# A change to a kernel

A Trainium2 kernel in raw Bass. Each change is traced through the code before it is run; then its result is given, and at the end why.

## The inputs

From the reference program:

~~~python
kernel_name = 'mk_conv_preact_d2_conv_nchw64_r2_238195'
~~~

The reference program's inputs, by name, type and shape:

~~~text
x: float32 [4, 32, 128, 128]
L0_conv_W_in: float32 [255, 32]
L0_conv_W_dw: float32 [85, 1, 3, 3]
L0_conv_fft_weight: float32 [85, 1, 1, 8, 5]
L0_conv_W_out: float32 [32, 85]
L1_conv_W_in: float32 [255, 32]
L1_conv_W_dw: float32 [85, 1, 3, 3]
L1_conv_fft_weight: float32 [85, 1, 1, 8, 5]
L1_conv_W_out: float32 [32, 85]
~~~

## The kernel

This version passes the check below. Parts that the changes do not touch are left out, as marked.

~~~python
from contextlib import ExitStack
import numpy as np
import concourse.bass as bass
import concourse.mybir as mybir
F32 = mybir.dt.float32
F16 = mybir.dt.float16
I32 = mybir.dt.int32
ALU = mybir.AluOpType
ACT = mybir.ActivationFunctionType
AX = mybir.AxisListType
LAYERS = 2
B, C, H, W = 4, 32, 128, 128
HID = 85
P = 8
Q = 4
BW = W // Q
TH, TW = 16, 8
PIX = TH * TW
STRIPS = BW // TW
TPS = H // TH
TPI = STRIPS * TPS
LT = B * TPI
TILES = LAYERS * LT
ALL = LAYERS * B * STRIPS
SC = (H + 2) * TW
SW = H * TW
IW = H * BW
GC = Q * HID
XS = 16.0
WS = 32.0
BS = 256.0
US = 1 / 128
SS = XS * WS
# ... lines 34 to 42 stand in the diff
HELD = 3
YS = 3
PAIRS, GROUPS_OF_TILES = TILES // PAIR, TILES // GROUP
SPECTRA = (0, 0, 1)
KH = P * (P // 2 + 1)
A, BB, T = range(3)
KINDS = 3
GROUPS = [((HI, 0, HI), (HI, 1, HI)),
          ((HI, 0, LO), (HI, 1, LO)),
          ((LO, 0, HI), (LO, 1, HI)),
          ((HI, -1, HI), (HI, -1, LO))]
PASSES = [(A, -1), (A, 0), (A, 1), (BB, -1), (BB, 0), (BB, 1), (T, -1)]
# ... lines 55 to 61 left out
THIRDS = [(k, q) for q in range(Q) for k in range(3)]
THIRDS_BY_ACT = {0: THIRDS[0:1], 2: THIRDS[1:2], 3: THIRDS[2:3], 4: THIRDS[3:4]}
SPECTRA_BY_ACT = [(0, 0), (1, 0)]
SPECTRA_BY_POOL = [(k, q) for k in range(3) for q in range(Q) if (k, q) not in SPECTRA_BY_ACT]
ROW_STEPS = (0, 0, 0, 1, 1, 1, 2, 2, 3, 3)
PIECES = ((0, 72), (72, H))
FIRST_LOADS = [[(PAIRS_HI[0:2] + PAIRS_HI[4:6] + PAIRS_HI[8:9], PAIRS_LO[0::2], THIRDS[0:4]),
                (PAIRS_HI[2:4] + PAIRS_HI[6:8] + PAIRS_HI[9:12], PAIRS_LO[1::2], THIRDS[4:9]), ([], [], THIRDS[9:12])],
               [(PAIRS_HI[i::2], PAIRS_LO[i::2], THIRDS[i::2]) for i in range(2)]]
FIRST_SPECTRA = [[(0, 0), (0, 1), (0, 2), (2, 0), (2, 1)], [(1, 0), (1, 1), (1, 2), (1, 3), (0, 3), (2, 2), (2, 3)]]
STATS = [(0, 0), (0, 1), (0, 2), (1, 0), (0, 3), (1, 1), (1, 2), (1, 3)]
JOINED = 2
# ... lines 74 to 80 stand in the diff
    with ctx:
        def sb(name, shape, dt=F32):
            return ctx.enter_context(nc.sbuf_tensor(name, shape, dt))
        def sem(name):
            return ctx.enter_context(nc.semaphore(name))
        x = sb("x", [128, B, H, BW])
        edge1 = sb("edge1", [128, B, 2, H])
        xn = sb("xn", [128, H, TW + 2])
        parts = [sb(f"parts{i}", [128, 2, 3, SC], F16) for i in range(2)]
        stack = [sb(f"stack{i}", [128, KINDS, Q, SC], F16) for i in range(2)]
        yo = [sb(f"yo{i}", [128, SW]) for i in range(2)]
        edge = [yo[0][:, :].rearrange("p (b s h) -> p b s h", b=B, s=2), edge1]
        waves_sb = sb("waves", [128, 2, 128], F16)
        bas, inv = waves_sb[:, 0, :], waves_sb[:, 1, :]
        id16 = sb("id16", [128, 128], F16)
# ... lines 96 to 99 left out
        turned_results = sb("turned_results", [128, 2 * OUT * Q * BLOCKS * BLOCK])
        raw = [turned_results[:, 0:12 * HID], yo[1][:, 0:12 * HID]]
        last = turned_results[0:KH, (2 * OUT - 1) * Q * BLOCKS * BLOCK:]
        fold_sb, fft = last[:, 0:128], [last[:, 128 + HID * i:128 + HID * (i + 1)] for i in range(LAYERS)]
        ones = sb("ones", [3, 128])
        win = [r[:, 0:3 * HID] for r in raw]
        wdw = [r[:, 3 * HID:] for r in raw]
        vh = sb("vh", [128, 9, HID], F16)
        vl = sb("vl", [128, 9, HID], F16)
        wh = sb("wh", [128, 3 * HID], F16)
        wl = sb("wl", [128, 3 * HID], F16)
        amax = sb("amax", [128, LAYERS, 3])
        top = sb("top", [3, LAYERS])
        spread = sb("spread", [3, LAYERS, 3])
        tops = sb("tops", [128, LAYERS, 2])
        p2 = sb("p2", [128, LAYERS, 2])
        ip2 = sb("ip2", [128, LAYERS, 2])
        cw = [sb(f"cw{i}", [128, NPASS, HID], F16) for i in range(LAYERS)]
        pw = [sb(f"pw{i}", [128, 2, HID], F16) for i in range(LAYERS)]
        weff = [sb(f"weff{i}", [128, HID]) for i in range(LAYERS)]
        wo = [sb(f"wo{i}", [128, BLOCKS, C]) for i in range(LAYERS)]
        columns = sb("columns", [128, 2 * LAYERS + 3])
        gsc = [columns[:, i:i + 1] for i in range(LAYERS)]
        osc = [columns[:, LAYERS + i:LAYERS + i + 1] for i in range(LAYERS)]
        ve, power, table = (columns[:, 2 * LAYERS + i:2 * LAYERS + i + 1] for i in range(3))
        st = [sb(f"st{i}", [128, 2 * STRIPS, 6]) for i in range(LAYERS)]
        gathered = sb("gathered", [128, Q, 2 * STRIPS * 6])
        apart = gathered
        inside = sb("inside", [128, 2])
        mv = sb("mv", [128, len(STATS), 2])
# ... lines 130 to 152 stand in the diff
        s_id = sem("s_id")
        s_waves = sem("s_waves")
        s_fold_in = sem("s_fold_in")
        s_w = [sem(f"s_w{i}") for i in range(LAYERS)]
        s_wo = sem("s_wo")
        s_wo_scaled = sem("s_wo_scaled")
        s_x0 = [sem(f"s_x0_{i}") for i in range(STRIPS)]
        s_apart = sem("s_apart")
        s_joined = sem("s_joined")
        s_x1 = sem("s_x1")
        s_rows = {strip: sem(f"s_rows{strip}") for strip in ROWS_BESIDE}
        s_edge_in = [sem(f"s_edge_in{i}") for i in range(2)]
# ... lines 165 to 169 left out
        s_fold = sem("s_fold")
# ... lines 171 to 204 left out
        s_xt = sem("s_xt")
        s_dft = sem("s_dft")
        s_xfh = sem("s_xfh")
        s_xfl = sem("s_xfl")
        s_xs_first = [[sem(f"s_xs_first_{by}_{h}") for by in ("sp", "pool")] for h in range(2)]
        s_xs = [sem(f"s_xs{i}") for i in range(HELD)]
        s_xs_act = [sem(f"s_xs_act{i}") for i in range(HELD)]
        s_z = sem("s_z")
        s_y = sem("s_y")
        s_yh = sem("s_yh")
        s_yl = sem("s_yl")
        s_gate = sem("s_gate")
        s_gelu = sem("s_gelu")
        s_s = sem("s_s")
# ... lines 219 to 225 stand in the diff
        def need(eng, semaphore, value):
            if value > 0:
                eng.wait_ge(semaphore, value)
        def steps():
            return range(-LEAD, TILES + DRAIN)
        def live(i, offset):
            return 0 <= i + offset < TILES
        def layer(tile):
            return tile // LT
# ... lines 235 to 241 stand in the diff
            return strip + 3 + 2 * (strip // STRIPS) + (1 if strip % STRIPS < STRIPS - 1 else 2)
        def splits(strip, n):
            return len(ORDER) * (strip + 1) + n + 1
        def load_pair(eng, strip, load, loaded, a=0, z=SC):
            k, q = load
            (part, dx, _), (part2, dx2, _) = GROUPS[k]
            src = parts[strip % 2][C * q:C * q + C, part, dx + 1:dx2 + 2, a:z]
            if dx2 == dx:
                src = src.broadcast_to([C, 2, z - a])
            eng.dma_start(stack[strip % 2][C * k:C * k + C, A:BB + 1, q, a:z], src).then_inc(loaded, 16)
        def load_third(eng, strip, load, loaded, a=0, z=SC):
            k, q = load
            z = min(z, SC - TW * k)
            eng.dma_start(stack[strip % 2][C * k:C * k + C, T, q, a:z],
                          parts[strip % 2][C * q:C * q + C, LO, 0, a + TW * k:z + TW * k]).then_inc(loaded, 16)
        def load_strip(eng, strip):
            need(eng, s_s, (strip - 1) * TPS)
# ... lines 259 to 269 left out
            event = EXCHANGE.get(strip, 0)
# ... lines 271 to 280 left out
        def load_rows(sp, strip, n):
            if n in ROWS_BESIDE.get(strip, {}):
                b, part = ROWS_BESIDE[strip][n]
                rows = H // (2 * STRIPS)
                sp.dma_start(x[:, b, rows * part:rows * part + rows, :].rearrange("p r w -> p (r w)"),
                             x_in[:, b * IW + rows * BW * part:b * IW + rows * BW * (part + 1)]).then_inc(s_rows[strip], 16)
# ... lines 287 to 290 left out
        def gather(sp, e):
            sp.wait_ge(s_sent, 16 * (e + 1 - JOINED))
            sp.wait_ge(s_mv, e)
            for q in range(Q):
                sp.dma_start(gathered[C * q:C * q + C, :, :],
# ... lines 296 to 298 left out
        def load_piece(eng, piece, by):
            (hi, lo, thirds), loaded = FIRST_LOADS[piece][by], s_first[piece][by]
            first, last = PIECES[piece]
            a, z = (TW * (1 + first) if first else 0), (TW * (1 + last) if last < H else SC)
# ... lines 303 to 305 left out
                eng.wait_ge(s_xh, before + ORDER.index(dx) + 1)
                for load in hi:
                    if load[0] == k:
                        load_pair(eng, 0, load, loaded[0], a, z)
            eng.wait_ge(s_xl, before + ORDER.index(1) + 1)
            for load in lo:
                load_pair(eng, 0, load, loaded[0], a, z)
            if piece == 0 and by < 2:
                for k, q in FIRST_SPECTRA[by]:
                    load_row(eng, 0, q, k, s_xs_first[0][by])
            eng.wait_ge(s_xl, before + ORDER.index(-1) + 1)
# ... lines 317 to 333 stand in the diff
            eng.wait_ge(s_stk[strip % 2][0], times * 16 * len(PAIRS_HI + PAIRS_LO))
            eng.wait_ge(s_stk[strip % 2][1], times * 16 * (len(THIRDS) - by_act))
            eng.wait_ge(s_act_thirds[strip % 2], times * 16 * by_act)
        def strip_loaded(eng, strip):
            if strip == 0:
                for kind in range(2):
                    for by, loads in enumerate(FIRST_LOADS[1]):
                        eng.wait_ge(s_first[1][by][kind], count(loads, kind))
            else:
                strip_stacked(eng, strip)
        def load_row(eng, h, q, k, loaded):
            need(eng, s_z, GROUP * (h - HELD + 1))
            eng.wait_ge((s_xfh, s_xfl)[SPECTRA[k]], h + 1)
            eng.dma_start(xs[C * k:C * k + C, h % HELD, q, :],
                          xf[C * q:C * q + C, h % 2, SPECTRA[k], :]).then_inc(loaded, 16)
# ... lines 349 to 351 left out
        def store(sp, strip):
            at = (strip - B * STRIPS) * SW
            sp.wait_ge(s_res, (strip + 1) * TPS // OUT)
            sp.dma_start(y_out[:, at:at + SW], yo[strip % 2][:, :]).then_inc(s_out[strip % 2], 16)
        @block.sync
        def _(sp):
            for k in range(STRIPS):
                rows = H // STRIPS
                sp.dma_start(x[:, 0, rows * k:rows * k + rows, :].rearrange("p r w -> p (r w)"),
                             x_in[:, rows * BW * k:rows * BW * (k + 1)]).then_inc(s_x0[k], 16)
            sp.dma_start(raw[0][:, :], w_raw[0]).then_inc(s_w[0], 16)
            sp.dma_start(edge[0][:, 0, :, :], edges_in[:, 0, :, :]).then_inc(s_edge_in[0], 16)
            sp.dma_start(waves_sb[:, :, :], waves).then_inc(s_waves, 16)
            for l in range(LAYERS):
                sp.dma_start(wo[l][:, :, :], w_out[l]).then_inc(s_wo, 16)
# ... lines 367 to 373 left out
            for strip in range(1, ALL):
# ... lines 375 to 377 left out
                if strip >= B * STRIPS + 2:
# ... lines 379 to 381 left out
            for parity in s_out:
                sp.wait_ge(parity, 16 * B * STRIPS // 2)
        @block.tensor
        def _(pe):
            mm = nc.tensor.matmul
            pe.wait_ge(s_id, 16)
            def weights(l, turned, folded):
# ... lines 389 to 392 left out
                mm(folded, fold_sb[:, :], fft[l][:, :], start=True, stop=True).then_inc(s_fold, 1)
            def spread_out(l, everywhere):
                pe.wait_ge(s_spread, l + 1)
                mm(everywhere, ones[:, :], spread[:, l, :], start=True, stop=True).then_inc(s_top, 1)
            def join(e):
                pe.wait_ge(s_apart, e + 1)
                mm(ps_o[:, 0:Q * 2 * STRIPS * 6], same, apart[:, :, :].rearrange("p q n -> p (q n)"),
                   start=True, stop=True).then_inc(s_joined, 1)
            join(0)
            weights(0, turned[0], folded[0])
            spread_out(0, everywhere[0])
            pe.wait_ge(s_waves, 16)
# ... lines 405 to 411 stand in the diff
                need(pe, s_xt, p if p != 1 else 0)
                bank = ps_s[1] if p == 1 else ps_xt
                for j in range(PAIR):
                    at = TW + PIX * ((PAIR * p + j) % TPS)
                    for part in (HI, LO):
                        col = 128 * (2 * j + part)
                        m = mm(bank[:, col:col + 128], parts[strip % 2][:, part, 1, at:at + PIX], id16[:, :],
                               start=True, stop=True)
                m.then_inc(s_xt_made, 1)
            def transform(p):
# ... lines 422 to 428 stand in the diff
                    m = mm(out, turned_pixels[:, j, LO, :], bas, start=False, stop=True)
                m.then_inc(s_dft, 1)
            turn(0)
            turn(1)
            warm(WARM[0])
            transform(0)
            transform(1)
            warm(WARM[1])
            def pixels(kind, i, q, dy, rows=128):
                at = TW * (1 + TH * (i % TPS) + dy)
                return stack[(i // TPS) % 2][0:rows, kind, q, at:at + PIX]
            def conv(i, q):
                w = cw[layer(i)]
                for m, (kind, dy) in enumerate(PASSES):
                    rows = 3 * C if kind == T else 128
                    mm(ps_s[i % 2][:, HID * q:HID * (q + 1)], pixels(kind, i, q, dy, rows), w[0:rows, m, :],
                       start=(q == 0 and m == 0), stop=False)
            def gate(i, bands):
                for q in bands:
                    t = mm(ps_g[:, HID * q:HID * (q + 1)], pixels(A, i, q, 0), pw[layer(i)][:, 1, :],
# ... lines 449 to 460 left out
            def stacks_loaded(tile, kind):
                strip = tile // TPS
                if strip == 0:
                    for by, loads in enumerate(FIRST_LOADS[tile // (TPS // 2)]):
                        need(pe, s_first[tile // (TPS // 2)][by][kind], count(loads, kind))
                elif kind == 0:
                    strip_stacked(pe, strip)
            def begins(tile):
                return tile % TPS == 0 or tile == TPS // 2
            def conv_begins(i):
# ... lines 471 to 473 left out
                if i % LT == 0:
                    pe.wait_ge(s_projection, PROJECTIONS * (layer(i) + 1))
                    pe.wait_ge(s_taps, TAPS * (layer(i) + 1))
            for i in steps():
                if i > 0 and live(i, 0):
                    need(pe, s_f, i - 1)
                    conv_begins(i)
                    conv(i, 0)
                if live(i, 2):
                    if (i + 2) % LT == 0:
                        pe.wait_ge(s_projection, PROJECTIONS * (layer(i + 2) + 1))
                        pe.wait_ge(s_weff, layer(i + 2) + 1)
                    if (i + 2) % GROUP == 0:
                        spectra_loaded((i + 2) // GROUP)
                    need(pe, s_y, i + 2)
                    col = 128 * ((i + 2) % GROUP)
                    for q in range(Q):
# ... lines 491 to 506 stand in the diff
                    if tile == 2 * OUT:
# ... lines 508 to 527 stand in the diff
                    if i > 0:
                        conv(i, 1)
                if i in turning and i >= 0:
                    turn(turning[i])
# ... lines 532 to 537 stand in the diff
                    conv(0, 0)
# ... lines 539 to 546 stand in the diff
                    mm(s[:, 0:GC], inv, yh[:, k, :], start=False, stop=False)
                    need(pe, s_yl, i + 1)
                    mm(s[:, 0:GC], inv, yl[:, k, :], start=False, stop=True).then_inc(s_s, 1)
        @block.scalar
        def _(act):
            act.dma_start(squares_sb[:, :, :], squares).then_inc(s_id, 16)
            act.dma_start(fft[0][:, :], w_fft[0]).then_inc(s_w[0], 16)
            act.dma_start(fold_sb[:, :], fold).then_inc(s_fold_in, 16)
            def hi_of_projection(l):
                act.wait_ge(s_scaled, l + 1)
                need(act, s_projection, PROJECTIONS * l)
                need(act, s_wl, l)
                nc.scalar.activation(wh[:, :], win[l], ACT.Copy).then_inc(s_wh, 1)
            def hi_of_taps(l):
                act.wait_ge(s_merged, l + 1)
                need(act, s_taps, TAPS * l)
                need(act, s_vl, l)
                nc.scalar.activation(vh[:, :, :].rearrange("p t o -> p (t o)"), wdw[l], ACT.Copy).then_inc(s_vh, 1)
            def rows(group):
                return slice(C * group, C * group + C)
            def projection(l, k):
# ... lines 568 to 570 left out
                nc.scalar.activation(pw[l][rows(k), :, :], w[rows(k), HID:3 * HID].rearrange("p (a o) -> p a o", a=2),
                                     ACT.Copy).then_inc(s_projection, 1)
            def taps(l, kind, k):
# ... lines 574 to 576 left out
                nc.scalar.activation(cw[l][rows(k), 3 * kind:3 * kind + 3, :], (vh, vl)[part][rows(k), dx + 1::3, :],
                                     ACT.Copy).then_inc(s_taps, 1)
            def third(l, k):
                act.wait_ge(s_vh, l + 1)
                nc.scalar.activation(cw[l][rows(k), 6, :], vh[rows(k), 3 * k, :], ACT.Copy).then_inc(s_taps, 1)
# ... lines 582 to 588 left out
            def hi(strip, dx, rows):
                nc.scalar.activation(
                    parts[strip % 2][:, HI, 1 + dx, TW:TW + SW].rearrange("p (r w) -> p r w", w=TW)[:, rows],
                    xn[:, rows, 1 + dx:1 + dx + TW], ACT.Copy).then_inc(s_xh, 1)
            def hi_part(strip, dx):
                act.wait_ge(s_xn, norms(strip))
                if dx == ORDER[0]:
                    if strip >= 2:
                        strip_loaded(act, strip - 2)
                hi(strip, dx, slice(0, H))
            act.wait_ge(s_table, 1)
            nc.scalar.activation(table[:, :], table[:, :], ACT.Gelu)
# ... lines 601 to 608 stand in the diff
                if h in (2, 3):
                    for by in range(2):
                        act.wait_ge(s_xs_first[h - 2][by], 16 * (len(FIRST_SPECTRA[by]) if h == 2 else 2 * 3))
                elif h > 3:
                    act.wait_ge(s_xs[(h - 2) % HELD], 16 * (3 * Q - len(SPECTRA_BY_ACT)) * ((h - 4) // HELD + 1))
                    act.wait_ge(s_xs_act[(h - 2) % HELD], 16 * len(SPECTRA_BY_ACT) * ((h - 4) // HELD + 1))
                nc.scalar.activation(xf[:, h % 2, 0, :], ps_x[:, :], ACT.Copy, scale=US).then_inc(s_xfh, 1)
            act.wait_ge(s_xn, 2)
            hi(0, ORDER[0], slice(*PIECES[0]))
            hi(0, ORDER[1], slice(*PIECES[0]))
            turned_over(0)
            turned_over(1)
            hi_of_projection(0)
            hi_of_spectrum(0)
            hi(0, ORDER[2], slice(*PIECES[0]))
            act.wait_ge(s_xn, 4)
            hi(0, ORDER[0], slice(*PIECES[1]))
            hi_of_taps(0)
            for n in range(PROJECTIONS):
                placing(0, n)
            for n in (6, 11, 12, 13, 10):
                placing(0, n)
            load_piece(act, 0, 2)
# ... lines 632 to 639 stand in the diff
                    nc.scalar.activation(g[:, i % 2, :], ps_g[:, 0:GC], ACT.Gelu,
                                         scale=gsc[layer(i)][:, 0:1]).then_inc(s_gelu, 1)
                if i in turning and i != -1:
                    turned_over(turning[i])
                if live(i, 2):
                    need(act, s_y, i + 3)
                    need(act, s_s, i + 3 - YS)
# ... lines 647 to 652 stand in the diff
                strip, mine = staged(i, {1: 1, 3: 3, 5: 5}, {2: 1, 3: 3, 5: 5})
                if i >= 0:
                    for part in mine:
                        hi_part(strip, ORDER[part // 2])
                for h in range(2, GROUPS_OF_TILES):
                    for n, (k, q) in enumerate(SPECTRA_BY_ACT):
                        if row_at(h, 0) + n == i:
                            load_row(act, h, q, k, s_xs_act[h % HELD])
                strip = i // TPS + 1
                if i >= 0 and i % TPS in THIRDS_BY_ACT and strip < ALL:
                    act.wait_ge(s_xl, splits(strip, ORDER.index(-1)))
                    need(act, s_s, (strip - 1) * TPS)
                    for load in THIRDS_BY_ACT[i % TPS]:
# ... lines 666 to 670 left out
                if 70 <= i <= 119 and i % TPS in (TPS - 2, TPS - 1):
                    placing(1, 2 * ((i + 2) // TPS - 9) + (i % TPS == TPS - 1))
        @block.gpsimd
        def _(pool):
# ... lines 675 to 680 left out
            def edge_out(b, side):
                strip = STRIPS * b + (STRIPS - 1) * side
                pool.wait_ge(s_res, (strip + 1) * TPS // OUT)
                pool.wait_ge(s_joined, JOINED)
                need(pool, s_edge, 16 * (2 * b + side))
                nc.gpsimd.tensor_copy(out_edge[:, :], x[:, b, :, (BW - 1) * side]).then_inc(s_out_edge, 1)
            def edge_across(b, side):
                pool.wait_ge(s_out_edge, 2 * b + side + 1)
                if side:
                    dst, src = edge[1][C:128, b, 0, :], out_edge[0:128 - C, :]
                else:
                    pool.wait_ge(s_cleared, 1)
                    dst, src = edge[1][0:128 - C, b, 1, :], out_edge[C:128, :]
# ... lines 694 to 697 left out
            for i in steps():
# ... lines 699 to 701 left out
                for h in range((i + 4) // GROUP, (i + 8) // GROUP + 1):
                    for n, (k, q) in enumerate(SPECTRA_BY_POOL):
                        if 2 <= h < GROUPS_OF_TILES and row_at(h, n) == i:
                            load_row(pool, h, q, k, s_xs[h % HELD])
                if live(i, 2):
                    k, k3 = i % 2, (i + 2) % YS
                    need(pool, s_s, i + 3 - YS)
                    need(pool, s_yh, i + 3)
                    nc.gpsimd.tensor_tensor(yl[:, k3, :], y32[:, k, :], yh[:, k3, :], ALU.subtract).then_inc(s_yl, 1)
                for e, at in AGGREGATING.items():
                    if i == at:
                        root(e)
                strip = (i - 4) // TPS - 1
                if 0 <= strip < B * STRIPS and strip % STRIPS in (0, STRIPS - 1):
                    b, side = strip // STRIPS, strip % STRIPS // (STRIPS - 1)
                    if i % TPS == 4:
                        edge_out(b, side)
                    if i % TPS == 5:
                        edge_across(b, side)
        @block.vector
        def _(dve):
# ... lines 723 to 728 left out
            def maxima(l):
                dve.wait_ge(s_w[l], 32)
                for k, (rows, w) in enumerate(((128, win[l]), (128, wdw[l]), (KH, fft[l][:, :]))):
                    last = v.tensor_reduce(amax[0:rows, l, k:k + 1], w, AX.X, ALU.max, apply_absolute_value=True)
# ... lines 733 to 739 left out
            def scales(l):
# ... lines 741 to 750 left out
                dve.wait_ge(s_wo, 16 * LAYERS)
                v.tensor_scalar(wo[l][:, :, :].rearrange("p b c -> p (b c)"), wo[l][:, :, :].rearrange("p b c -> p (b c)"),
# ... lines 753 to 755 left out
            def merge(l):
                taps = wdw[l].rearrange("p (t o) -> p t o", t=9)
                dve.wait_ge(s_scaled, l + 1)
                v.scalar_tensor_tensor(taps, taps, ip2[:, l, 1:2],
                                       win[l][:, None, 0:HID].broadcast_to([128, 9, HID]),
                                       ALU.mult, ALU.mult).then_inc(s_merged, 1)
            def lo_of_projection(l):
                dve.wait_ge(s_wh, l + 1)
                need(dve, s_projection, PROJECTIONS * l)
                v.tensor_tensor(wl[:, :], win[l], wh[:, :], ALU.subtract).then_inc(s_wl, 1)
            def lo_of_taps(l):
                dve.wait_ge(s_vh, l + 1)
                need(dve, s_taps, TAPS * l)
# ... lines 769 to 774 left out
            def first_taps():
                dve.wait_ge(s_vl, 1)
                for part, groups in ((vh, slice(0, 3 * C)), (vl, slice(C, 2 * C))):
# ... lines 778 to 782 left out
            def image_stats(b, n):
                rows = H // (2 * STRIPS)
                if b == 0:
                    dve.wait_ge(s_x0[n // 2], 16)
                elif b == 1:
                    need(dve, s_x1, 16 if n == 0 else 0)
# ... lines 789 to 797 left out
                last = v.bn_stats(st[0][:, n, :], x[:, b, rows * n:rows * n + rows, :].rearrange("p r w -> p (r w)"))
                if n == 2 * STRIPS - 1:
# ... lines 800 to 803 left out
            def part_bands(b):
                need(dve, s_joined, b)
                v.tensor_tensor(apart[:, :, :],
                                st[0][:, :, :].rearrange("p a b -> p (a b)")[:, None, :].broadcast_to([128, Q, 2 * STRIPS * 6]),
                                own[:, :, None].broadcast_to([128, Q, 2 * STRIPS * 6]), ALU.mult).then_inc(s_apart, 1)
            def half_stats(strip, h):
# ... lines 810 to 813 left out
                last = v.bn_stats(st[1][:, 2 * k + h, :], x[:, b, row:row + H // 2, TW * k:TW * k + TW])
                if h == 1 and k == STRIPS - 1:
                    last.then_inc(s_st, 1)
            def aggregate(e):
                if e < JOINED:
                    dve.wait_ge(s_joined, e + 1)
                    v.bn_aggr(mv[:, e, :], ps_o[:, 0:Q * 2 * STRIPS * 6]).then_inc(s_mv, 1)
# ... lines 821 to 823 left out
            def variance(e):
                dve.wait_ge(s_mv, e + 1)
                v.tensor_scalar(ve[:, :], mv[:, e, 1:2], EPS, None, ALU.add).then_inc(s_var, 1)
# ... lines 827 to 829 left out
            def refine_more(e):
                dve.wait_ge(s_nr1, e + 1)
                v.tensor_scalar(nr[:, 2:3], nr[:, 1:2], -0.5, 1.5, ALU.mult, ALU.add).then_inc(s_nr2, 1)
# ... lines 833 to 839 left out
            def normalize(strip, rows):
                l, b, k = place(strip)
                e = STATS.index((l, b))
                left, right = (1 if k == 0 else 0), TW + (1 if k == STRIPS - 1 else 2)
                v.tensor_scalar(xn[:, rows, left:right], x[:, b, rows, TW * k + left - 1:TW * k + right - 1],
                                mv[:, e, 0:1], rstd[:, e:e + 1], ALU.subtract, ALU.mult).then_inc(s_xn, 1)
                if k in (0, STRIPS - 1):
# ... lines 847 to 851 left out
                    v.tensor_scalar(xn[:, rows, (TW + 1) * side], edge[l][:, b, side, rows],
                                    mv[:, e, 0:1], rstd_edge[:, e, side:side + 1],
                                    ALU.subtract, ALU.mult).then_inc(s_xn, 1)
            def norm(strip):
                l, b, _ = place(strip)
                dve.wait_ge(s_norm, STATS.index((l, b)) + 1)
                dve.wait_ge(s_xl, splits(strip - 1, len(ORDER) - 1))
                normalize(strip, slice(0, H))
            def norm_piece(piece):
                dve.wait_ge(s_norm, 1)
                normalize(0, slice(*PIECES[piece]))
            def lo(strip, dx, rows):
                part = parts[strip % 2][:, :, 1 + dx, TW:TW + SW].rearrange("p a (r w) -> p a r w", w=TW)
                v.tensor_tensor(part[:, LO, rows], xn[:, rows, 1 + dx:1 + dx + TW], part[:, HI, rows],
                                ALU.subtract).then_inc(s_xl, 1)
            def lo_part(strip, dx):
                dve.wait_ge(s_xn, norms(strip))
                dve.wait_ge(s_xh, splits(strip, ORDER.index(dx)))
                lo(strip, dx, slice(0, H))
            def lo_piece(piece, *shifts):
                dve.wait_ge(s_xn, 2 * piece + 2)
                for dx in shifts:
                    dve.wait_ge(s_xh, len(ORDER) * piece + ORDER.index(dx) + 1)
                    lo(0, dx, slice(*PIECES[piece]))
            def lo_of_spectrum(h):
                dve.wait_ge(s_xfh, h + 1)
                v.scalar_tensor_tensor(xf[:, h % 2, 1, :], ps_x[:, :], US, xf[:, h % 2, 0, :],
# ... lines 879 to 885 stand in the diff
                v.memset(parts[i][:, :, :, SC - TW:SC], 0.0).then_inc(s_zero, 1)
            for l in range(LAYERS):
                v.memset(pw[l][:, :, :], 0.0).then_inc(s_zero, 1)
            link(v.memset(inside[:, :], 1.0))
            v.memset(inside[0:C, 0:1], 0.0)
            v.memset(inside[128 - C:128, 1:2], 0.0)
            link(v.memset(own[:, :], 0.0))
            for q in range(Q):
                last = v.memset(own[C * q:C * q + C, q:q + 1], 1.0)
            link(last)
            dve.wait_ge(s_id, 16)
            v.tensor_copy(id16[:, :], id32).then_inc(s_id16, 1)
            for n in range(2 * STRIPS):
# ... lines 899 to 915 left out
            norm_piece(1)
            lo_of_spectrum(0)
            lo_piece(0, ORDER[2])
            lo_piece(1, ORDER[0])
            spectrum(0)
            lo_of_taps(0)
            first_taps()
            for i in steps():
                if i in leaving:
                    lo_of_spectrum(leaving[i])
                if live(i, -1):
# ... lines 927 to 933 stand in the diff
                    need(dve, s_z, i + 3)
                    need(dve, s_yl, i + 1)
                    v.tensor_tensor(y32[:, k, :].rearrange("p (q o) -> p q o", q=Q),
                                    ps_z[:, 0:GC].rearrange("p (q o) -> p q o", q=Q),
                                    weff[layer(i + 2)][:, None, :].broadcast_to([128, Q, HID]),
                                    ALU.mult).then_inc(s_y, 1)
                if live(i, -1):
# ... lines 941 to 963 stand in the diff
                    if l == LAYERS - 1 and tile % TPS == 0:
# ... lines 965 to 976 stand in the diff
                if i == -2:
                    lo_piece(1, *ORDER[1:])
                    norm(1)
                if i == -1:
                    lo_part(1, ORDER[0])
# ... lines 982 to 990 stand in the diff
                    if i in beside:
                        image_stats(b, beside.index(i))
                if i == SUMMING[1][-1]:
                    part_bands(1)
                for e, at in AGGREGATING.items():
                    if 0 <= i - at < len(NORMALIZING):
                        for piece in NORMALIZING[i - at]:
                            piece(e)
                for piece, at in ((scale, 36), (merge, 40), (lo_of_projection, 44), (lo_of_taps, 48)):
                    if i == at:
                        piece(1)
def fourier():
    yy, xx = np.meshgrid(np.arange(P), np.arange(P), indexing="ij")
    values, heights, sources, seen = [], [], [], set()
    for kh in range(P):
        for kw in range(P // 2 + 1):
# ... lines 1007 to 1012 left out
            if mirror == (kh, kw):
                values.append(np.cos(theta))
                heights.append(1 / P)
                sources.append(src[:1])
            else:
                for wave in (np.cos(theta), np.sin(theta)):
                    values.append(wave)
                    heights.append(np.sqrt(2) / P)
                    sources.append(src)
    assert len(values) == P * P
    return [v.reshape(-1) for v in values], heights, sources
def constants():
# ... lines 1025 to 1027 left out
    for n, (wave, height, src) in enumerate(zip(values, heights, sources)):
# ... lines 1029 to 1033 left out
        for way, (one, root) in enumerate(scales):
            held = np.sign(wave) * np.where(size > 0.9, one, np.where(size > 0.1, root, 0.0))
            for half in range(2):
                for p in range(P * P):
                    full[way, (half * P + p // P) * TW + p % P, half * P * P + n] = held[p]
# ... lines 1039 to 1041 left out
    return {"waves": np.stack([full[0], full[1].T], 1).astype(np.float16),
            "squares": np.stack([np.eye(128), np.tile(np.eye(C), (Q, Q))], 1).astype(np.float32),
            "fold": fold.astype(np.float32)}
def kernel(**inputs):
    import concourse.bacc as bacc
    from concourse.bass_utils import run_bass_kernel_spmd
    x = np.asarray(inputs["x"]).reshape(B, C, H, Q, BW).transpose(3, 1, 0, 2, 4)
    edges = np.zeros((Q, C, B, 2, H), x.dtype)
    edges[1:, :, :, 0] = x[:-1, ..., -1]
    edges[:-1, :, :, 1] = x[1:, ..., 0]
    arrays = {"x": np.ascontiguousarray(x).reshape(Q * C, B * IW), "edges": edges.reshape(Q * C, B, 2, H)}
    for l in range(LAYERS):
        raw = {k: np.asarray(inputs[f"L{l}_conv_{k}"]) for k in ("W_in", "W_dw", "fft_weight", "W_out")}
        w_in = np.tile(raw["W_in"].T, (Q, 1))
        w_dw = np.broadcast_to(raw["W_dw"].reshape(HID, 9).T.reshape(9 * HID), (Q * C, 9 * HID))
        arrays[f"w_raw{l}"] = np.ascontiguousarray(np.concatenate([w_in, w_dw], 1))
        arrays[f"w_fft{l}"] = np.ascontiguousarray(raw["fft_weight"].reshape(HID, -1).T)
        w_out = np.zeros((BLOCKS * BLOCK, C), np.float32)
        w_out[0:HID] = raw["W_out"].T
        arrays[f"w_out{l}"] = np.ascontiguousarray(np.tile(w_out.reshape(BLOCKS, BLOCK, C).transpose(1, 0, 2), (128 // BLOCK, 1, 1)))
# ... lines 1062 to 1065 left out
    y = nc.dram_tensor("out_y", (Q * C, B * IW), F32, kind="ExternalOutput").ap()
    sums = [nc.dram_tensor(f"sums{e}", (128, 2 * STRIPS * 6), F32, kind="Internal").ap() for e in range(len(STATS))]
    per_layer = [[ap[f"{k}{l}"] for l in range(LAYERS)] for k in ("w_raw", "w_fft", "w_out")]
    build(nc, ap["x"], ap["edges"], *per_layer, ap["waves"], ap["squares"], ap["fold"], sums, y)
    got = run_bass_kernel_spmd(nc, [{"in_" + k: a for k, a in arrays.items()}], core_ids=[0])
    y = got.results[0]["out_y"].reshape(Q, C, B, STRIPS, H, TW)
    return np.ascontiguousarray(y.transpose(2, 1, 4, 0, 3, 5)).reshape(B, C, H, W)
~~~

## The check

Each version is built for the chip and then run in the instruction-level simulator with its race detector on. The run must end, and the outputs must be finite and agree with the reference within bounds. A version can fail by a data race, a semaphore race, a deadlock, NaN or inf, wrong values, a read of memory that it has not written, or a refusal by the build. The simulator fills memory that was never written with NaN and refuses most reads of bytes that still belong to an earlier tile.

## Change 1, to the kernel above

~~~diff
--- before.py
+++ after.py
@@ -34,9 +34,9 @@
 EPS = 1e-5
 HI, LO = 0, 1
 LEAD = 2
-DRAIN = 3
+DRAIN = 4
 WARM = (2, 20)
-OUT = 4
+OUT, BEHIND = 4, 7
 PAIR, GROUP = 2, 4
 BLOCK = 32
 BLOCKS = -(-HID // BLOCK)
@@ -74,7 +74,7 @@
 EXCHANGE = {4: 2, 5: 3, 8: 4, 9: 5, 13: 6, 17: 7}
 ROWS_BESIDE = {2: {n: (2, n) for n in range(4)}, 3: {n: (2, 4 + n) for n in range(4)}}
 ROWS_BESIDE.update({4 + k: {1: (3, 2 * k), 3: (3, 2 * k + 1)} for k in range(4)})
-SUMMING = {1: (0, 4, 5, 7, 9, 10, 11, 12), 2: (17, 19, 20, 21, 24, 25, 27, 28), 3: (33, 35, 41, 43, 49, 52, 57, 60)}
+SUMMING = {1: (0, 2, 4, 5, 7, 9, 11, 12), 2: (17, 19, 20, 21, 24, 25, 27, 28), 3: (33, 35, 41, 43, 49, 52, 57, 60)}
 AGGREGATING = {1: 13, 2: 36, 3: 44, 4: 68, 5: 76, 6: 108, 7: 140}
 def build(nc, x_in, edges_in, w_raw, w_fft, w_out, waves, squares, fold, sums, y_out):
     ctx = ExitStack()
@@ -130,23 +130,21 @@
         nr = sb("nr", [128, 3])
         rstd = sb("rstd", [128, len(STATS)])
         rstd_edge = sb("rstd_edge", [128, len(STATS), 2])
-        xt = sb("xt", [128, PAIR, 2, 128], F16)
+        xt = sb("xt", [128, 2, PAIR, 2, 128], F16)
         xf = sb("xf", [128, 2, 2, GROUP * 128], F16)
         xs = sb("xs", [3 * C, HELD, Q, GROUP * 128], F16)
         g = sb("g", [128, 2, GC])
         y32 = sb("y32", [128, 2, GC])
         yh = sb("yh", [128, YS, GC], F16)
         yl = sb("yl", [128, YS, GC], F16)
-        xts = [xt, yh[:, :, :].rearrange("p k o -> p (k o)")[:, 0:PAIR * 2 * 128].rearrange(
-            "p (a b n) -> p a b n", a=PAIR, b=2)]
-        f = sb("f", [128, 2, Q, BLOCKS * BLOCK])
+        f = sb("f", [128, Q, BLOCKS * BLOCK])
         ft = turned_results[:, :].rearrange("p (t q b n) -> p t q b n", q=Q, b=BLOCKS, n=BLOCK)
         def bank(name):
             return ctx.enter_context(nc.psum_tensor(name, [128, 512], F32))
         ps_s = [bank("ps_s0"), bank("ps_s1")]
-        ps_xt, ps_x, ps_g, ps_z = (bank(n) for n in ("ps_xt", "ps_x", "ps_g", "ps_z"))
-        ps_os = [bank("ps_o0"), bank("ps_o1")]
-        ps_o = ps_os[0]
+        ps_g, ps_z = bank("ps_g"), bank("ps_z")
+        ps_o4 = ctx.enter_context(nc.psum_tensor("ps_o4", [128, 4, 512], F32))
+        ps_o, ps_warm, ps_xt, ps_x = (ps_o4[:, n, :] for n in range(4))
         turned = [ps_g[0:3, 0:128], ps_o[0:3, 0:128]]
         folded = [ps_z[:, 8:8 + HID], ps_o[:, 128:128 + HID]]
         everywhere = [ps_z[:, 0:3], ps_o[:, 256:259]]
@@ -219,7 +217,6 @@
         s_f = sem("s_f")
         s_ft = sem("s_ft")
         s_o = sem("s_o")
-        s_o_half = sem("s_o_half")
         s_res = sem("s_res")
         s_out = [sem(f"s_out{i}") for i in range(2)]
         block = ctx.enter_context(nc.Block())
@@ -235,7 +232,7 @@
         def place(strip):
             return strip // (B * STRIPS), strip // STRIPS % B, strip % STRIPS
         def staged(i, parts_of_a_strip, first):
-            strip, at = (2, i) if i < TPS - 1 else ((i + 1) // TPS + 2, (i + 1) % TPS)
+            strip, at = i // TPS + 2, i % TPS
             table = first if strip == 2 else parts_of_a_strip
             return strip, [table[at]] if at in table and strip < ALL else []
         def norms(strip):
@@ -317,17 +314,20 @@
             for load in thirds:
                 load_third(eng, 0, load, loaded[1], a - 2 * TW if a else 0, z - 2 * TW if z < SC else SC)
         def turns_at(p):
-            return PAIR * p - 13 if p >= 9 else p - 4
+            return PAIR * (p - p % 2) - 11 + p % 2 if p >= 8 else p - 4
         def transforms_at(p):
-            return turns_at(p) + (1 if p >= 4 else 0)
+            h = p // 2
+            return turns_at(p) if h == 1 else 2 * h - 2 if h < 4 else GROUP * h - 8
         def leaves_at(h):
-            return {1: 0, 2: 3, 3: 5}[h] if h < 4 else GROUP * h - 8
+            return {1: 0, 2: 3, 3: 5}[h] if h < 4 else GROUP * h - 7
         def row_at(h, n):
-            return {2: 3, 3: 6}[h] + n // 4 if h < 4 else GROUP * h - 8 + ROW_STEPS[n]
+            return {2: 3, 3: 6}[h] + n // 4 if h < 4 else GROUP * h - 7 + ROW_STEPS[n]
         turning = {turns_at(p): p for p in range(2, PAIRS)}
-        transforming = {transforms_at(p): p for p in range(2, PAIRS)}
+        transforming = {}
+        for p in range(2, PAIRS):
+            transforming.setdefault(transforms_at(p), []).append(p)
         leaving = {leaves_at(h): h for h in range(1, GROUPS_OF_TILES)}
-        leaving_high = {leaves_at(h) - (1 if h >= 4 else 0): h for h in range(1, GROUPS_OF_TILES)}
+        leaving_high = {transforms_at(2 * h): h for h in range(2, GROUPS_OF_TILES)}
         def strip_stacked(eng, strip):
             by_act = len(sum(THIRDS_BY_ACT.values(), []))
             times = (strip + 1) // 2
@@ -405,7 +405,7 @@
             pe.wait_ge(s_id16, 1)
             def warm(n):
                 for _ in range(n):
-                    mm(ps_os[1][:, 0:256], bas, waves_sb[:, :, :].rearrange("p a n -> p (a n)"), start=True, stop=True)
+                    mm(ps_warm[:, 0:256], bas, waves_sb[:, :, :].rearrange("p a n -> p (a n)"), start=True, stop=True)
             def turn(p):
                 strip = PAIR * p // TPS
                 pe.wait_ge(s_xl, (1 if p < 2 else 1 + len(ORDER)) if strip == 0 else splits(strip, 0))
@@ -422,7 +422,8 @@
                 pe.wait_ge(s_xt, p + 1)
                 if p % 2 == 0:
                     need(pe, s_xfl, p // 2)
-                turned_pixels = xts[1] if p == 1 else xt
+                    need(pe, s_res, p // 2 - 3)
+                turned_pixels = xt[:, p % 2]
                 for j in range(PAIR):
                     out = ps_x[:, 128 * ((PAIR * p + j) % GROUP):128 * ((PAIR * p + j) % GROUP) + 128]
                     mm(out, turned_pixels[:, j, HI, :], bas, start=True, stop=False)
@@ -491,16 +492,16 @@
                         z = mm(ps_z[:, HID * q:HID * (q + 1)], xs[:, (i + 2) // GROUP % HELD, q, col:col + 128],
                                pw[layer(i + 2)][0:3 * C, 0, :], start=(q == 0), stop=(q == Q - 1))
                     z.then_inc(s_z, 1)
-                if i == 7:
+                if i == 8:
                     pe.wait_ge(s_res, 1)
                     weights(1, turned[1], folded[1])
-                if i == 8:
+                if i == 9:
                     spread_out(1, everywhere[1])
                 if i == 13:
                     pe.wait_ge(s_res, 2)
                     join(1)
-                if live(i, -6) and i % OUT == 2:
-                    tile = i - 6
+                if live(i, -BEHIND) and i % OUT == BEHIND % OUT:
+                    tile = i - BEHIND
                     k = tile % (2 * OUT)
                     if tile == OUT:
                         pe.wait_ge(s_weff, LAYERS)
@@ -508,20 +509,19 @@
                         pe.wait_ge(s_mv, JOINED)
                     need(pe, s_ft, tile + OUT)
                     need(pe, s_res, tile // OUT)
+                    need(pe, s_xt, min(PAIR * (tile // OUT) + 10, PAIRS))
+                    need(pe, s_xfl, min(tile // OUT + 4, GROUPS_OF_TILES))
                     if tile % LT == 0:
                         pe.wait_ge(s_wo_scaled, layer(tile) + 1)
-                    for n in range(2):
-                        if n == 1:
-                            pe.wait_ge(s_o_half, tile // OUT + 1)
-                        for block in range(BLOCKS):
-                            for half in range(2):
-                                rows = slice(BLOCK * (2 * half + n), BLOCK * (2 * half + n + 1))
-                                out = ps_os[half][:, 0:OUT * 2 * BLOCK].rearrange("p (t n x) -> p t n x", n=2, x=BLOCK)
-                                for q in range(Q):
-                                    o = mm(out[C * q:C * q + C, :, n, :], wo[layer(tile)][rows, block, :],
-                                           ft[rows, k:k + OUT, q, block, :],
-                                           start=(block == 0), stop=(block == BLOCKS - 1))
-                        o.then_inc((s_o_half, s_o)[n], 1)
+                    for block in range(BLOCKS):
+                        for n in range(4):
+                            rows = slice(BLOCK * n, BLOCK * (n + 1))
+                            out = ps_o4[:, n, 0:OUT * BLOCK].rearrange("p (t x) -> p t x", x=BLOCK)
+                            for q in range(Q):
+                                o = mm(out[C * q:C * q + C, :, :], wo[layer(tile)][rows, block, :],
+                                       ft[rows, k:k + OUT, q, block, :],
+                                       start=(block == 0), stop=(block == BLOCKS - 1))
+                    o.then_inc(s_o, 1)
                 if live(i, 0):
                     need(pe, s_gelu, i)
                     gate(i, range(Q // 2))
@@ -532,6 +532,8 @@
                 if live(i, 0):
                     gate(i, range(Q // 2, Q)).then_inc(s_gate, 1)
                     conv(i, 2)
+                    for p in transforming.get(i, []):
+                        transform(p)
                     conv(i, 3)
                 if i == -1:
                     conv_begins(0)
@@ -539,8 +541,9 @@
                     conv(0, 1)
                 if i in turning and i < 0:
                     turn(turning[i])
-                if i in transforming:
-                    transform(transforming[i])
+                if i < 0:
+                    for p in transforming.get(i, []):
+                        transform(p)
                 if live(i, 0):
                     s, k = ps_s[i % 2], i % YS
                     need(pe, s_yh, i + 1)
@@ -601,8 +604,8 @@
             act.wait_ge(s_zero, 4 + LAYERS)
             def turned_over(p):
                 act.wait_ge(s_xt_made, p + 1)
-                need(act, s_dft, p if p != 1 else 0)
-                nc.scalar.activation((xts[1] if p == 1 else xt[:, :, :, :]).rearrange("p a b n -> p (a b n)"),
+                need(act, s_dft, p - 1)
+                nc.scalar.activation(xt[:, p % 2].rearrange("p a b n -> p (a b n)"),
                                      (ps_s[1] if p == 1 else ps_xt)[:, :], ACT.Copy).then_inc(s_xt, 1)
             def hi_of_spectrum(h):
                 act.wait_ge(s_dft, 2 * h + 2)
@@ -632,8 +635,8 @@
             hi(0, ORDER[1], slice(*PIECES[1]))
             hi(0, ORDER[2], slice(*PIECES[1]))
             for i in steps():
-                if i in leaving_high:
-                    hi_of_spectrum(leaving_high[i])
+                if i == 0:
+                    hi_of_spectrum(1)
                 if live(i, 0):
                     need(act, s_gate, i + 1)
                     need(act, s_f, i - 1)
@@ -647,6 +650,8 @@
                     nc.scalar.activation(yh[:, (i + 2) % YS, :], y32[:, i % 2, :], ACT.Copy).then_inc(s_yh, 1)
                 if i == -1:
                     turned_over(turning[i])
+                if i in leaving_high:
+                    hi_of_spectrum(leaving_high[i])
                 if i < 0:
                     for dx in (ORDER[0:1], ORDER[1:])[i + LEAD]:
                         hi_part(1, dx)
@@ -879,7 +884,7 @@
                                        ALU.mult, ALU.subtract).then_inc(s_xfl, 1)
             v.memset(table[:, :], 0.0).then_inc(s_table, 1)
             v.memset(ones[:, :], 1.0)
-            v.memset(f[:, :, :, HID:], 0.0)
+            v.memset(f[:, :, HID:], 0.0)
             link(v.memset(amax[:, :, :], 0.0))
             for i in range(2):
                 v.memset(parts[i][:, :, :, 0:TW], 0.0).then_inc(s_zero, 1)
@@ -927,7 +932,8 @@
                     k = (i - 1) % 2
                     need(dve, s_s, i)
                     need(dve, s_gelu, i)
-                    v.tensor_tensor(f[:, k, :, 0:HID], ps_s[k][:, 0:GC].rearrange("p (q o) -> p q o", q=Q),
+                    need(dve, s_ft, i - 1)
+                    v.tensor_tensor(f[:, :, 0:HID], ps_s[k][:, 0:GC].rearrange("p (q o) -> p q o", q=Q),
                                     g[:, k, :].rearrange("p (q o) -> p q o", q=Q), ALU.mult).then_inc(s_f, 1)
                 if live(i, 2):
                     k = i % 2
@@ -941,23 +947,20 @@
                     dve.wait_ge(s_f, i)
                     need(dve, s_o, (i - 1 - 2 * OUT) // OUT + 1)
                     v.transpose(ft[:, (i - 1) % (2 * OUT), :, :, :].rearrange("p q b n -> p (q b n)"),
-                                f[:, (i - 1) % 2, :, :].rearrange("p q h -> p (q h)")).then_inc(s_ft, 1)
+                                f[:, :, :].rearrange("p q h -> p (q h)")).then_inc(s_ft, 1)
                 def split_beside():
                     strip, mine = staged(i, {0: 0, 2: 2, 4: 4, 6: 6}, {1: 0, 3: 2, 4: 4, 6: 6})
                     for part in mine:
                         if part == 0:
-                            if strip != STRIPS:
-                                norm(strip)
+                            norm(strip)
                         else:
                             lo_part(strip, ORDER[part // 2 - 1])
                 if i == 0:
                     lo_part(1, ORDER[2])
                 if i >= 0:
                     split_beside()
-                if i == (STRIPS - 2) * TPS:
-                    norm(STRIPS)
-                if live(i, -6) and i % OUT == 2:
-                    tile = i - 6
+                if live(i, -BEHIND) and i % OUT == BEHIND % OUT:
+                    tile = i - BEHIND
                     l, b, k = place(tile // TPS)
                     row = TH * (tile % TPS)
                     need(dve, s_o, tile // OUT + 1)
@@ -965,12 +968,10 @@
                         need(dve, s_out[k % 2], 16 * ((tile // TPS - B * STRIPS) // 2))
                     xv = x[:, b, row:row + OUT * TH, TW * k:TW * k + TW]
                     staging = yo[k % 2][:, TW * row:TW * (row + OUT * TH)].rearrange("p (r w) -> p r w", w=TW)
-                    for half in range(2):
-                        old, new = (r.rearrange("p (t s r) w -> p t s r w", t=OUT, s=2)[:, :, half, :, :]
-                                    for r in (xv, xv if l + 1 < LAYERS else staging))
-                        o = v.tensor_tensor(new, ps_os[half][:, 0:OUT * 2 * BLOCK].rearrange(
-                            "p (t r w) -> p t r w", t=OUT, w=TW), old, ALU.add)
-                    o.then_inc(s_res, 1)
+                    old, new = (r.rearrange("p (t n r) w -> p t n r w", t=OUT, n=4)
+                                for r in (xv, xv if l + 1 < LAYERS else staging))
+                    v.tensor_tensor(new, ps_o4[:, :, 0:OUT * BLOCK].rearrange("p n (t r w) -> p t n r w", t=OUT, w=TW),
+                                    old, ALU.add).then_inc(s_res, 1)
                     if l + 1 < LAYERS:
                         dve.wait_ge(s_res, tile // OUT + 1)
                         half_stats(tile // TPS, tile % TPS // OUT)
@@ -982,9 +983,9 @@
                     lo_part(1, ORDER[1])
                 if i == 2:
                     maxima(1)
-                if i == 7:
+                if i == 8:
                     turned_maxima(1)
-                if i == 8:
+                if i == 9:
                     scales(1)
                     spectrum(1)
                 for b, beside in SUMMING.items():
~~~

### Trace

1. Hunks in order.
- `DRAIN` 3→4; `BEHIND = 7`.
- `SUMMING[1]` steps moved.
- `xt` gets two slots, `xts` goes; `f` gets one slot; `ps_o4` spans four banks, aliased as `ps_o, ps_warm, ps_xt, ps_x` (n = 0..3).
- `s_o_half` removed.
- `staged` moves one step later.
- `turns_at`, `transforms_at`, `leaves_at`, `row_at`, `transforming`, `leaving_high` retimed.
- `warm` writes `ps_warm`.
- `transform` waits `s_res >= p//2 - 3`, reads `xt[:, p % 2]`.
- `weights(1)`, `spread_out(1)` move to steps 8, 9; the out-projection runs at i = tile+7, writes all four banks, waits on `s_xt`, `s_xfl`.
- Transforms move between `conv(i, 2)` and `conv(i, 3)`.
- `turned_over` waits `s_dft >= p - 1`; `hi_of_spectrum(h)` moves after the `yh` copy.
- DVE: `f` memset, `s_ft` wait, transpose, `norm(STRIPS)` special case removed, one residual add over `ps_o4`, steps 8, 9.

2. Sizes. TPS = 8, LT = 128, TILES = 256, PAIRS = 128, 64 groups. PSUM: 2 + 2 + 4 = 8 banks, which is the whole memory. SBUF: `xt` grows 1024 bytes, `f` shrinks 4·96·4 = 1536 bytes. Net shrink.

3. Timetable. Output group G (tile 4G) is projected on PE at step 4G+7 and added on DVE at step 4G+7; last G = 63 at 259, inside `range(-2, 260)`. `turns_at`: p = 2..7 give -2..3; p = 8 gives 5, p = 9 gives 6, p = 10 gives 9, p = 11 gives 10. So p = 2h turns at 4h-11 and p = 2h+1 at 4h-10. Transforms: p = 2, 3 at -2, -1; h = 2 at 2; h = 3 at 4; h ≥ 4 at 4h-8, both pairs together. `lo_of_spectrum(h)` at 4h-7.

4. Does the projection overwrite `ps_xt` or `ps_x` unread? At 4G+7 it waits `s_xt >= 2G+10`, pairs up to 2G+9, turned at 4(G+4)-10 = 4G+6 and copied by ACT at that step. It waits `s_xfl >= G+4`, group G+3, read at 4G+5. `s_xfl` follows `s_xfh` through `dve.wait_ge(s_xfh, h + 1)`, so the ACT read is covered. The next transform is h = G+4 at 4G+8, after it. Both counts match the last users exactly. For G = 63 the `min` caps give 128 and 64, both reachable.

5. Does a transform overwrite `ps_x` before the residual add reads it? h = G+4 waits `s_res >= h - 3 = G+1`, the add of G. For h = 4: `s_res >= 1`, step 8 against the add at step 7. The odd pair follows on PE in the same step. That `need` closes bank 3.

6. Does a turn overwrite `ps_xt` (bank 2) before the add reads it? `turn` shows only `need(pe, s_xt, p if p != 1 else 0)` and the `s_xl` wait. Turn p = 2(G+5) runs at step 4G+9. On PE the transform at step 4G+8 has already waited `s_res >= G+1`, and that wait stands earlier in PE's stream. First case: G = 0, turn 10 at step 9, after transform 8 at step 8 with `s_res >= 1`. Last case: turns 126, 127 at 241, 242 (G = 58), after transform h = 62 at 240 with `s_res >= 59`. The borrowed wait covers every trip. Banks 0 and 1 are covered by `need(pe, s_res, tile // OUT)`.

7. Bank 0, layer-1 weights. `weights(1)` at step 8 waits `s_res >= 1`; `spread_out(1)` at 9; DVE reads at 8 and 9; the projection at 11 waits `s_weff >= LAYERS`. `join(1)` at 13 waits `s_res >= 2` (add at 11); the projection at 15 waits `s_mv >= JOINED`. `join(0)` is read by `aggregate(0)` before `s_norm`, long before step 7. The bodies of `turned_maxima`, `scales`, `spectrum` are left out. A bank-0 read by DVE at step 9 against PE writes on banks 2, 3 is no conflict.

8. Row tiles. The Trainium skill, PSUM — Partial Sum Buffer, warns that different row tiles may not write one bank at once. Row group n now writes bank n only, which satisfies it. Each q has `start=(block == 0)` in its own quadrant and bank; the zero region is bank × quadrant, so the 16 groups stay independent. Turns at 4G+5, 4G+6 and transforms at 4G+8 use 128 rows on banks 2, 3; they are separated from the projection by the waits of steps 4 to 6 (`s_xt`, `s_xfl`, `s_res` via `s_o`).

9. `xt` slots. `turned_over(p)` writes slot p%2 after `s_dft >= p - 1`, meaning transform p-2 done. Turn 8 at step 5 needs transform 6 at step 4; p = 9 at 6 needs transform 7 at 4. p = 6 at ACT step 2 needs transform 4 at PE step 2, which needs `s_xt >= 5`, `6` (steps 0, 1) and `s_xfl >= 2` (DVE step 0). p = 7 at 3 needs transform 5, step 2. p = 4 at 0 needs transform 2 at -2. No cycle: ACT step 2 runs gelu, `turned_over(6)`, then `yh` of tile 4, while PE's closing `s_yh >= 3` was met at step 0.

10. Spectra deadlock test. `hi_of_spectrum(h)` at ACT 4h-8 needs the PE transform of that step, which needs the add at DVE 4h-9, which needs `s_o` from PE 4h-9, which needs `s_xfl` from 4h-11. All backward. Rows load from 4h-7 to 4h-4 and are used at PE 4h-2. `load_row` needs `s_z >= 4h - 8`, tile 4h-9, made at step 4h-11. `hi_of_spectrum(h)` waits rows of h-2, loaded by 4h-12 (for h = 4, by step 5). For h = 2: ACT step 2, DVE step 3, rows at 3..5, used at 6. For h = 3: transform at 4 needs `s_xfl >= 3` from DVE step 3; ACT step 4; rows 6..8. `hi_of_spectrum(1)` stays at step 0 by its own line.

11. Single `f`. The multiply at step i waits `s_ft >= i - 1`, the transpose of tile i-2; the transpose waits `s_f >= i`. The pad columns are set by the memset over all of `f[:, :, HID:]`.

12. `ft` ring of 8. The transpose of tile t waits `s_o >= (t - 8)//4 + 1`. Tile 8 at DVE step 9 needs `s_o >= 1` (PE step 7); tile 12 at 13 needs 2 (step 11). The projection needs `s_ft >= tile + 4`, made at step tile+4.

13. `staged`. Strip s: norm at 8(s-2), hi at +1, +3, +5, lo at +2, +4, +6. First turn of strip s is p = 4s at 8s-11 = 8(s-2)+5, after the first lo part. The turns of strip s-2 on the same `parts` slot end at 8s-22, and ACT has waited on `s_xt_made` for them before `hi` at 8s-15. ACT's thirds load from step 8(s-1), after the last lo. `norm(4)` now runs at step 16 in `split_beside`, after `AGGREGATING[1] = 13`; `NORMALIZING` is left out, and the removed line ran it at the same step 16. Layer 1, strip 16: norm at 112, image 0 finished at 35. Strip 28: norm at 208, aggregated at 140. Norm of strip s precedes its own residual writes; the neighbour column of strip s-1 is overwritten at 8(s-1)+7, after norm(s) at 8s-16.

14. Residual add. Operand `p t n r w`: 4·4·4·8 = 512 elements. Bank n holds pixels 32n..32n+31, rows 4n..4n+3 of each tile; `(t n r)` = 64 rows matches. The `x` view merges t, n, r; the PSUM view has t, n and 32 contiguous elements. One PSUM input. A step of one bank stays in the partition, per the Trainium skill, SBUF — State Buffer. `half_stats` of strip 3 ends at step 35, before aggregation at 36.

15. Weighing. No printed line shows a fault. The riskiest new access is `turn` writing bank 2 after the residual add reads it; `need(pe, s_res, p // 2 - 3)` in the preceding transform closes it. Remaining risk is a race in left-out lines or a refusal of the four-bank operand. The forecast is a pass.

Verdict before the run: it passes the check (chance of passing: 77 in 100).

### Result

The version failed with a data race.

~~~text
RaceCondition: Single-core race (core 0)
WRITE(turned_results) without proper synchronization with prior op READ(turned_results) which is PE instruction #471, but this WRITE is only synchronized with PE instructions through #469.
Prior Instruction I-1725 :  PE Matmult out=[dt.float32@ps_o4_set+128:[[2048, 128], [1, 85]]] in=[dt.float32@turned_results_set+2901:[[3072, 40], [1, 85]], dt.float32@turned_results_set+2688:[[3072, 40], [1, 128]]] start_tensor_calc=True stop_tensor_calc=True tile_size=(64, 128) tile_position=(0, 0)  update:S[s_fold]++1
Current Instruction I-23565 : DVE StreamTranspose wait:S[s_f]>=8 out=[dt.float32@turned_results_set+2688:[[3072, 128], [1, 384]]] in=[dt.float32@f_set:[[384, 128], [1, 384]]]  update:S[s_ft]++1
~~~

## Trying a fix

The write is the DVE `v.transpose` at step 8: tile 7, slot 7, columns 2688 to 3071 of `turned_results`. The prior read is PE #471, the fold matmul of `weights(1)`, reading `fold_sb` at 2688 and `fft[1]` at 2901. Both lie in `last`, the same slot. With `weights(1)` at step 7, the read preceded tile 7's `s_s` increment, on which the multiply and then the transpose depend. `if i == 8:` moved it behind that increment. The wait for `s_z >= 11` covers PE only up to the products before `weights(1)`, likely #469. The transpose must wait for the second `s_fold`. Returning `weights(1)` to step 7 would deadlock: its `s_res >= 1` needs that step's later projection. The other first-lap slots hold no layer-1 weights.

~~~diff
--- before.py
+++ after.py
@@ -946,4 +946,6 @@
                 if live(i, -1):
                     dve.wait_ge(s_f, i)
+                    if i == 2 * OUT:
+                        dve.wait_ge(s_fold, LAYERS)
                     need(dve, s_o, (i - 1 - 2 * OUT) // OUT + 1)
                     v.transpose(ft[:, (i - 1) % (2 * OUT), :, :, :].rearrange("p q b n -> p (q b n)"),
~~~

`s_fold` reaches 2 only when the layer-1 fold matmul completes, so slot 7 is overwritten after its last printed read. No cycle appears: PE reaches `weights(1)` at step 8 with `s_f >= 7`, `s_y >= 10` and `s_res >= 1`, all from DVE step 7 or earlier. The patch adds no memory. What remains is a second fault hidden by this early stop, in the four-bank operand or the retimed spectra; a pass is more likely than not. Chance of passing: 77 in 100.

The patched version passed the check.

The run confirms that a wait for the second `s_fold` before tile 7's transpose cures the race, and the check found no second failure behind it; the patched version was not run on a chip. The retiming of change 1 stays whole. The patch gives up one overlap: DVE's step-8 transpose can no longer run before the layer-1 fold matmul has completed. Attributing #469 to the products before `weights(1)` remains a likelihood, since lines there are left out.

## Why change 1 failed

A semaphore wait orders a write only after the reads that precede the counted increment. The Trainium skill, PSUM — Partial Sum Buffer, has matmuls complete in program order, so tile 7's `s_s` vouched for every earlier PE read, and for none issued later.

By the code the pair is unordered on a chip too. An early transpose would corrupt the folded layer-1 weights (not run).

The trace in hindsight. Step 7 examined the moved `weights(1)` only as "Bank 0, layer-1 weights". It checked the PSUM output and never the SBUF inputs `fold_sb` and `fft[l]`.

Step 12, "`ft` ring of 8", gave its examples from tile 8 on and did not ask what the first eight transposes overwrite. For tiles 0 to 7 the `s_o` value is 0 or less, so `need` emits no wait. The patched version supplies the missing one for tile 7.

The printed lines `last = turned_results[0:KH, (2 * OUT - 1) * ...:]`, `fold_sb, fft = last[...]` and `ft = turned_results[:, :].rearrange(...)` were enough to see the overlap. Step 15's "No printed line shows a fault" is therefore false.

Three slips have no part in the race. Step 14 paired the `half_stats` of strip 3 with the wrong aggregation: step 36 is `AGGREGATING[2]`, for `(0, 2)`, while those statistics belong to `(1, 0)`, aggregated at step 44. Step 13's formula misses strip 2, whose own table puts the norm at step 1 and the first `hi_part` at step 2. Its `8s-22` for the last turn of strip s-2 fails for s = 2 and s = 3, where pairs 3 and 7 turn at steps -1 and 3; both still come before the `hi_part` that rewrites the slot. The counts in steps 2, 3, 4, 6 and 9 hold.

To carry over. When a one-off instruction moves to a later step, resolve each of its input operands to the tensor it aliases. Then check that the next write of those bytes, here the first trip of a ring, is still ordered after the moved read: by a wait on that read's own increment, as in the patch, or on one ordered after it.
